# A change to a kernel

A Trainium2 kernel in raw Bass. Each change is traced through the code before it is run; then its result is given, and at the end why.

## The inputs

The reference program's inputs, by name, type and shape:

~~~text
x: float32 [8, 112, 256]
ctx_1024: float32 [8, 375, 256]
mask_1xSxS2_ik0: int32 [1, 112, 375]
mask_BxSxS2_ik1: int32 [8, 112, 375]
g_xattn: float32 [4]
g_ffn: float32 [4]
L0_xattn_qkv_w: float32 [768, 256]
L0_xattn_qkv_b: float32 [768]
L0_xattn_sa_out_w: float32 [256, 256]
L0_xattn_sa_out_b: float32 [256]
L0_xattn_in_proj_w: float32 [768, 256]
L0_xattn_in_proj_b: float32 [768]
L0_xattn_mha_out_w: float32 [256, 256]
L0_xattn_mha_out_b: float32 [256]
L0_xattn_lin1_w: float32 [1024, 256]
L0_xattn_lin1_b: float32 [1024]
L0_xattn_lin2_w: float32 [256, 1024]
L0_xattn_lin2_b: float32 [256]
L0_xattn_ln1_g: float32 [256]
L0_xattn_ln1_b: float32 [256]
L0_xattn_ln2_g: float32 [256]
L0_xattn_ln2_b: float32 [256]
L0_xattn_ln3_g: float32 [256]
L0_xattn_ln3_b: float32 [256]
L0_ffn_W_r: float32 [256, 256]
L0_ffn_W_k: float32 [256, 256]
L0_ffn_W_v: float32 [256, 256]
L0_ffn_mu_r: float32 [256]
L0_ffn_mu_k: float32 [256]
L1_xattn_Wq: float32 [256, 128]
L1_xattn_bq: float32 [128]
L1_xattn_Wk: float32 [256, 128]
L1_xattn_bk: float32 [128]
L1_xattn_Wv: float32 [256, 128]
L1_xattn_bv: float32 [128]
L1_xattn_Wo: float32 [128, 256]
L1_xattn_bo: float32 [256]
L1_ffn_gate_w: float32 [16, 256]
L1_ffn_Wg: float32 [16, 512, 256]
L1_ffn_Wu: float32 [16, 512, 256]
L1_ffn_Wd: float32 [16, 256, 512]
L1_ffn_Ws_g: float32 [512, 256]
L1_ffn_Ws_u: float32 [512, 256]
L1_ffn_Ws_d: float32 [256, 512]
L2_xattn_Wq: float32 [256, 256]
L2_xattn_bq: float32 [256]
L2_xattn_Wk: float32 [256, 256]
L2_xattn_bk: float32 [256]
L2_xattn_Wv: float32 [256, 256]
L2_xattn_bv: float32 [256]
L2_xattn_Wo: float32 [256, 256]
L2_xattn_bo: float32 [256]
L2_ffn_ln1_w: float32 [2, 256]
L2_ffn_ln1_b: float32 [2, 256]
L2_ffn_ln2_w: float32 [2, 256]
L2_ffn_ln2_b: float32 [2, 256]
L2_ffn_wq: float32 [2, 256, 256]
L2_ffn_wk: float32 [2, 256, 256]
L2_ffn_wv: float32 [2, 256, 256]
L2_ffn_wo: float32 [2, 256, 256]
L2_ffn_bq: float32 [2, 256]
L2_ffn_bk: float32 [2, 256]
L2_ffn_bv: float32 [2, 256]
L2_ffn_bo: float32 [2, 256]
L2_ffn_gate_w: float32 [2, 256, 8]
L2_ffn_gate_b: float32 [2, 8]
L2_ffn_e_w1: float32 [2, 8, 256, 1024]
L2_ffn_e_b1: float32 [2, 8, 1024]
L2_ffn_e_w2: float32 [2, 8, 1024, 256]
L2_ffn_e_b2: float32 [2, 8, 256]
L3_xattn_w_q: float32 [256, 1024]
L3_xattn_w_k: float32 [256, 1024]
L3_xattn_w_v: float32 [256, 1024]
L3_xattn_w_o: float32 [1024, 256]
L3_ffn_w_gate: float32 [1024, 256]
L3_ffn_w_up: float32 [1024, 256]
L3_ffn_w_down: float32 [256, 1024]
~~~

## The kernel

This version passes the check below. Parts that the changes do not touch are left out, as marked.

~~~python
from contextlib import ExitStack
import numpy as np
import concourse.bass as bass
from concourse import mybir
F32 = mybir.dt.float32
BF16 = mybir.dt.bfloat16
I32 = mybir.dt.int32
U32 = mybir.dt.uint32
ALU = mybir.AluOpType
ACT = mybir.ActivationFunctionType
AX_X = mybir.AxisListType.X
B, T, C = 8, 112, 256
S2 = 375
P = 128
KC = C // P
LANES = 4
ITERS = B // LANES
TOP2 = 2
PAIRS = B * TOP2
SEQ_ITEMS = LANES * TOP2
SEQ_SLOTS = 4
KEY_TILES, KEY_W = 3, S2 // 3
# ... lines 23 to 35 left out
ROWS = ["sa_b", "ln1_g", "ln1_b", "l0_bv", "l0_bo", "ln2_g", "ln2_b", "lin2_b", "ln3_g", "ln3_b",
        "l1_bv", "l1_bo", "l2_bv", "l2_bo"]
# ... lines 38 to 43 left out
        self.sem, self.base, self.times, self.lanes = sem, base, times, lanes
    def at(self, it, r=0, j=0):
        return self.sem, it * (self.times * self.lanes) + (self.base + r * self.lanes + j + 1)
# ... lines 47 to 56 left out
        sem, base = known[name]
# ... lines 58 to 61 left out
    def __init__(self, tiles, heads, d, keys, key_tiles, wq, wk, wv, bq=None, bk=None, bv=None,
                 mask=None, guard=False, masked=None, by_parity=None, q_rows=None, turned=None):
        self.tiles, self.heads, self.d, self.keys, self.key_tiles = tiles, heads, d, keys, key_tiles
# ... lines 65 to 72 left out
        self.wq, self.wk, self.wv, self.bq, self.bk, self.bv = wq, wk, wv, bq, bk, bv
# ... lines 74 to 85 left out
def flamingo(nc, A, out):
    ctx = ExitStack()
    with ctx:
        def sb(name, shape, dt=F32):
            return ctx.enter_context(nc.sbuf_tensor(name, shape, dt))
        def make(name):
            return ctx.enter_context(nc.semaphore(name))
        known = {}
        def phase(turns, one=(), lanes=LANES, **times):
            return phase_signals(known, make, turns, one, lanes, times)
        psum = ctx.enter_context(nc.psum_tensor("psum", [P, 8, 512], F32))
        bank = [psum[:, i, :] for i in range(8)]
        bank_s, bank_t = bank[0:4], bank[4:8]
        bank_bf = [b.bitcast(BF16) for b in bank]
        X = sb("x_state", [T, B, C])
# ... lines 101 to 120 left out
        parity = sb("head_parity", [P, 2])
# ... lines 122 to 124 left out
        norm0 = sb("norm_columns_l0", [P, 4, KC])
# ... lines 126 to 145 left out
        LB = 4864
        arena = sb("arena", [P, LANES * LB])
        at = {"n": 0}
# ... lines 149 to 153 left out
        def three(ap, k):
            return ap.rearrange("p (k n) -> p k n", k=k)
# ... lines 156 to 158 left out
        w_r, w_k, w_v = (three(cut(region0, 512), 2) for _ in range(3))
# ... lines 160 to 181 left out
        xn, xa, y, xT, cT, qT, kT, V, E, PT, spread, wide, ga, accs, split, E_odd = ([] for _ in range(16))
        off = {}
# ... lines 184 to 213 left out
        lanes = arena[:, :].rearrange("p (j w) -> p j w", j=LANES)
        PT_all = lanes[:, :, off["p"]:off["p"] + 4 * T]
        PT_odd = [lanes[:, :, off["w"] + 2 * T:off["w"] + 5 * T],
                  stream[:, 24 * P:24 * P + LANES * 3 * T].rearrange("p (j w) -> p j w", j=LANES)]
# ... lines 218 to 223 stand in the diff
        def pair_of(h, start, n):
            return lanes[:, 2 * h:2 * h + 2, start:start + n]
# ... lines 226 to 245 left out
        hrow = [three(arena[0:T, j * LB + n:j * LB + n + 2 * C], 2) for j in range(LANES)]
# ... lines 247 to 249 left out
        before = arena[0:T, LB + n:LB + n + T]
# ... lines 251 to 269 left out
        def col(name, i=0, n=1):
            at_ = 0
            for k, v in COLS.items():
                if k == name:
                    return cols[:, at_ + i:at_ + i + n]
                at_ += v
        def row(name, n=T):
            return rows[0:n, ROWS.index(name), :]
        def row2(l, name, n=T):
            return rows[0:n, l * len(ROWS2) + ROWS2.index(name), :]
        NORM_A, NORM_B, NORM_A2, NORM_B2 = range(4)
# ... lines 281 to 300 left out
        a0 = Attention(2, 4, 32, S2, KEY_TILES, w_q0, w_k0, w_v0, "l0_bq", "l0_bk", row("l0_bv", KEY_W),
                       mask=no_mask, masked=twice, turned=turned_wide)
        a1 = Attention(1, 1, 128, S2, KEY_TILES, w_q1, w_k1, w_v1, "l1_bq", "l1_bk", row("l1_bv", KEY_W),
                       mask=lambda j: maskb[0], guard=True, masked=twice, turned=turned_wide)
        a2 = Attention(2, 8, 16, S2, KEY_TILES, w_q2, w_k2, w_v2, "l2_bq", "l2_bk", row("l2_bv", KEY_W),
                       mask=lambda j: maskb[j], masked=twice, turned=turned_stream,
                       by_parity=V_keys, q_rows=parity_q)
# ... lines 308 to 311 left out
        a3 = Attention(8, 2, 64, S2, KEY_TILES, w_q3, w_k3, w_v3, mask=no_mask, masked=twice, turned=turned_stream)
        one = ("rstd_ready", "veps_ready")
        use = {k: n * ITERS for n, k in enumerate(("l0x", "l0f", "l1x", "rt", "l2x", "f0", "l3x", "l3f"))}
        s_xst, s_xvar, s_xveps, s_xrstd = (make(n) for n in ("x_summed", "x_var_ready", "x_veps_ready", "x_rstd_ready"))
        p_x = phase(1, x_added=1)
        p_l0x = phase(ITERS, one + ("rows_made",), **norm_counts(4), turned=3, xT_ready=3, proj_out=3, residual=2, rows_made=3, summed=1,
                      x_shifted=1, x_added=1, hid=1, hid_a=1, hid_b=1, **attn_counts(a0))
        p_l0f = phase(ITERS, one + ("mixed_prev", "mixed"), **norm_counts(1), turned=1, mixed_prev=2, mixed=2, rk=1, k_relu=1, k_sq=1, sig=1, proj_out=1, gated=1, x_added=1)
        p_l1x = phase(ITERS, one, **norm_counts(1), turned=1, xT_ready=1, proj_out=1, x_added=1,
# ... lines 321 to 323 left out
        two = dict(lanes=2)
        p_ex = phase(E1 // EX_SLOTS, gu_out=1, e_gelu=1, e_hid=1, e_out=1, e_kept=1, lanes=EX_SLOTS)
# ... lines 326 to 331 stand in the diff
            p_f.append(phase(ITERS, one + gate_steps + ("ids_ready", "cw_turned", "cwT_ready", "g_step", "hmean_sum", "hmean_ready"), **norm_counts(3 - l, 2 - 2 * l), turned=2, xT_ready=2,
                             proj_out=1, acc_kept=1, hmean_sum=l, hmean_ready=l, ids_ready=l, g_out=1, g_val=1,
                             g_maxed=1, g_step=5 + l, cw_turned=1, cwT_ready=1, cw_spread=1, b2_out=1, acc_ready=1,
                             **{n: 1 for n in gate_steps}, **attn_counts(af[l])))
        p_m.append(phase(MAX_TURNS, lanes=1, tok_turned=TOK_SLOTS, tok_xT=TOK_SLOTS, tok_h_out=2 * TOK_SLOTS,
                         tok_gelu=2 * TOK_SLOTS, tok_y_out=TOK_SLOTS, tok_y_kept=TOK_SLOTS))
        p_m.append(phase(ITERS, lanes=1, gu_out=2 * SEQ_ITEMS, e_gelu=2 * SEQ_ITEMS,
                         e_out=SEQ_ITEMS, added=SEQ_ITEMS))
        p_l3x = phase(ITERS, one, **norm_counts(1), turned=1, xT_ready=1, proj_out=1, x_added=1,
                      **attn_counts(a3))
# ... lines 342 to 387 left out
        def x_norm(v, k, p, it, dst):
            wait_first(v, s_xrstd, it + (use[k] + 1))
            for j in range(LANES):
                b = it * LANES + j
                v.tensor_scalar(dst(j), x_at(it, j), x_mean[:, bass.ds(b, 1)], x_rstd[:, bass.ds(b, 1)],
                                ALU.subtract, ALU.mult).then_inc(p["normed"].sem, 1)
        def x_stats_ahead(v, k, p, it):
            x_stats(v, it + (use[k] + 1), (ITERS - 1) - it, lambda j: p["x_added"].at(it - 1, 0, j))
        def norm_stats(v, p, it, r, src, ready=None):
# ... lines 397 to 411 left out
        def norm_apply(v, p, it, r, src, dst):
            for j in range(LANES):
                if j % 2 == 0:
                    v.wait_ge(*p["rstd_ready"].at(it, 2 * r + j // 2))
                v.tensor_scalar(dst(j), src(j), mv[:, j, 0:1], rstd[:, j:j + 1], ALU.subtract,
                                ALU.mult).then_inc(p["normed"].sem, 1)
        def keep_busy(pe, to, n):
            for _ in range(n):
                pe.matmul(to[:, 0:P], ident[:, :], ident[:, :], start=True, stop=True)
# ... lines 421 to 427 stand in the diff
                    last = pe.transpose(bank_t[j][:, c * T:(c + 1) * T], src[j][:, c * P:(c + 1) * P],
                                        ident[0:T, 0:T])
                last.then_inc(p["turned"].sem, 1)
        def keep_turned(act, p, it, r):
            for j in range(LANES):
                act.wait_ge(*p["turned"].at(it, r, j))
                act.copy(xT[j], three(bank_t[j][:, 0:2 * T], 2)).then_inc(p["xT_ready"].sem, 1)
# ... lines 435 to 443 left out
        def keep_second(act, p, it, g, b):
            for j in range(LANES):
                act.wait_ge(*p["turned"].at(it, 1, 3 if j == 2 else j))
                for c in range(KC):
                    last = act.activation(h2w[j][:, it, c * T:(c + 1) * T], turned_second(j, c), ACT.Identity,
                                          bias=b[:, c:c + 1], scale=g[:, c:c + 1])
                last.then_inc(p["xT_ready"].sem, 1)
        def matmuls(pe, dst, pairs):
            n = len(pairs)
            for i, (l, r) in enumerate(pairs):
                last = pe.matmul(dst, l, r, start=(i == 0), stop=(i == n - 1))
            return last
        Q_AT = 384
# ... lines 457 to 463 stand in the diff
                    if free is not None:
                        pe.wait_ge(*free(j))
                    pe.wait_ge(*p["xT_ready"].at(it, rx, j))
                    if keys_ready is not None:
                        pe.wait_ge(*keys_ready(it, j))
# ... lines 469 to 475 stand in the diff
                f = slice(m * P, (m + 1) * P)
# ... lines 477 to 484 left out
            def scores_of(r):
                m, s = r // a.steps, r % a.steps
                for j in range(LANES):
# ... lines 488 to 493 stand in the diff
# ... lines 494 to 548 left out
            for m in range(a.tiles):
                for s in range(a.steps):
# ... lines 551 to 579 left out
                    if not more and onto is not None:
                        for j in range(2, LANES):
                            pe.wait_ge(*p["rowmin_ready"].at(it, r, j))
                            onto(j)
# ... lines 584 to 590 stand in the diff
                    v.wait_ge(*p["kq_out"].at(it, m, j))
# ... lines 592 to 597 stand in the diff
                    last = v.tensor_scalar(qT[j][:, 0, :], ps, -a.scale, None, ALU.mult)
                elif a.paired and not a.whole_pairs:
# ... lines 600 to 654 left out
            for m in range(a.tiles):
                for s in range(a.steps):
# ... lines 657 to 677 left out
# ... lines 678 to 684 stand in the diff
                act.wait_ge(*p["kq_out"].at(it, m, j))
                if a.bk is None:
                    last = act.copy(kT[j][:, 0:a.keys], bank_s[j][:, 0:a.keys])
                else:
                    last = act.activation(kT[j][:, 0:a.keys], bank_s[j][:, 0:a.keys], ACT.Identity,
                                          bias=col(a.bk, m))
                last.then_inc(p["k_ready"].sem, 1)
# ... lines 692 to 710 left out
# ... lines 711 to 717 stand in the diff
# ... lines 718 to 735 left out
        def attend_gpsimd(g, a, p, it, between=None):
# ... lines 737 to 752 left out
        def add_on(pe, j, row_of, residual=False, more=None):
            pe.matmul(bank_s[j][0:T, 0:C], ident[0:T, 0:T], row_of, start=True, stop=False)
            if residual:
                for c in range(KC):
                    pe.matmul(bank_s[j][0:T, c * P:(c + 1) * P], xT[j][:, c, :], ident[:, :], start=False, stop=False)
            if more is not None:
                pe.matmul(bank_s[j][0:T, 0:C], ident[0:T, 0:T], more, start=False, stop=False)
        def project_out(pe, p, it, r, w, ready, onto=False, stop=True):
            for j in range(LANES):
                pe.wait_ge(*ready(j))
                n = w.shape[1]
                for c in range(n):
                    last = pe.matmul(bank_s[j][0:T, 0:C], OT[j][:, c, :], w[:, c, :], start=(c == 0 and not onto),
                                     stop=(stop and c == n - 1))
                last.then_inc(p["proj_out"].sem, 1)
        def x_at(it, j):
            return X[:, it * LANES + j, :]
        def add_gated(v, p, it, src, gate, ready):
            for j in range(LANES):
                v.wait_ge(*ready(j))
                v.scalar_tensor_tensor(x_at(it, j), src(j), gates[0:T, gate:gate + 1], x_at(it, j), ALU.mult,
                                       ALU.add).then_inc(p["x_added"].sem, 1)
# ... lines 775 to 807 left out
        def ctx_ready(which):
            return lambda it, j: (s_ctx[j], it * 16 + (ctx_turn[which] * ITERS * 16 + 16))
# ... lines 810 to 864 left out
                context("l0", 1, j, p_l0x["v_out"].at(0, a0.tiles - 1, j))
# ... lines 866 to 868 left out
                context("l1", 0, j, p_l0x["v_out"].at(1, a0.tiles - 1, j))
            for j in range(LANES):
                context("l1", 1, j, p_l1x["v_out"].at(0, a1.tiles - 1, j))
# ... lines 872 to 892 left out
                    context("l2", it, j, p_l2x["v_out"].at(0, a2.tiles - 1, j) if it else None)
# ... lines 894 to 946 left out
                context("l3", 1, j, p_l3x["v_out"].at(0, a3.tiles - 1, j))
# ... lines 948 to 977 left out
                g.tensor_tensor(made[:, 2, :], row("ln2_b"), row("lin2_b"), ALU.add).then_inc(p["rows_made"].sem, 1)
# ... lines 979 to 985 left out
                    g.tensor_tensor(xa[j], xn[j], row("ln2_g"), ALU.mult).then_inc(p["residual"].sem, 1)
                for j in range(LANES):
                    g.wait_ge(*p["residual"].at(it, 0, j))
                    g.tensor_tensor(xa[j], xa[j], made[:, 2, :], ALU.add).then_inc(p["residual"].sem, 1)
# ... lines 990 to 1082 left out
        def _(act):
            act.wait_ge(s_x, 16 * 4)
# ... lines 1085 to 1102 stand in the diff
                    for m in range(0, 4):
                        last = act.activation(OT[j][:, m, :], bank_s[j][:, m * T:(m + 1) * T], ACT.Relu,
                                              bias=col("lin1_b", m))
                    last.then_inc(p["hid_a"].sem, 1)
            for it in range(ITERS):
                p = p_l0f
                for h in range(2):
# ... lines 1110 to 1114 left out
                    last.then_inc(p["mixed_prev"].sem, 1)
                act.activation(tiny[:, 19, 0:1], one_col[0:T, :], ACT.Sigmoid)
                for j in range(LANES):
# ... lines 1118 to 1127 stand in the diff
                    act.wait_ge(*p["turned"].at(it, 0, j))
                    act.copy(rxT[j], three(bank_t[j][:, 0:2 * T], 2)).then_inc(p["xT_ready"].sem, 1)
                for j in range(LANES):
                    b = it * LANES + j
                    act.copy(xnT_all[:, :, b, :], three(bank_t[j][:, 0:2 * T], 2)).then_inc(p["xT_spread"].sem, 1)
# ... lines 1133 to 1160 left out
            act.wait_ge(s_fold, 5)
            act.copy(normf[:, :, :], three(bank[7][:, 0:8 * KC], 8)).then_inc(s_folded, 1)
            for b in range(B):
# ... lines 1164 to 1171 stand in the diff
            def keep_gate_rows(p, l, it):
                act.wait_ge(*p["cw_turned"].at(it))
                act.copy(gate_rows_all[l], three(bank[6][0:E2, 0:LANES * T], LANES)).then_inc(p["cwT_ready"].sem, 1)
# ... lines 1175 to 1189 left out
            for l in range(2):
# ... lines 1191 to 1220 left out
                with act.Fori(0, turns) as it:
                    for r in range(TOK_SLOTS):
                        if r >= 2:
                            act.wait_ge(*p_m[0]["tok_y_out"].at(it, r - 2))
                        for m in range(8):
                            if m % 4 == 0:
                                act.wait_ge(*p_m[0]["tok_h_out"].at(it, 2 * r + m // 4))
                            last = act.activation(tok_hid[r % 2][:, m * P:(m + 1) * P],
                                                  bank[r % 2 * 2 + m // 4][:, m % 4 * P:(m % 4 + 1) * P],
                                                  ACT.Gelu, bias=b1q[:, r, m:m + 1])
# ... lines 1231 to 1238 stand in the diff
                act.activation(ga[u % 4], gate_bank[u % 3][0:T, :], ACT.Relu).then_inc(p["g_relu"].sem, 1)
# ... lines 1240 to 1249 left out
            square_of(2 * UNITS - 1)
# ... lines 1251 to 1257 stand in the diff
            last.then_inc(s_wsum, 1)
            pe.wait_ge(s_wl0, 16 * 3)
            for m in range(KC):
                for c in range(KC):
# ... lines 1262 to 1267 stand in the diff
                    pe.matmul(bank[2][:, c * C:(c + 1) * C], sv_T[:, m * KC + c, :], w_so[:, m, :], start=(m == 0),
# ... lines 1269 to 1271 left out
            last.then_inc(s_fold, 1)
# ... lines 1273 to 1276 left out
            last.then_inc(s_fold, 1)
            def turn_rows_of(dst, names):
                for n, i in enumerate(names):
                    for c in range(KC):
                        k = n * KC + c
# ... lines 1282 to 1293 stand in the diff
                    pe.wait_ge(*p["xT_ready"].at(it, 0, j))
                    for c in range(KC):
# ... lines 1296 to 1308 stand in the diff
                        dst = (bank_s if m < 4 else bank_t)[j]
                        last = matmuls(pe, dst[:, m % 4 * T:(m % 4 + 1) * T],
# ... lines 1311 to 1339 stand in the diff
            for it in range(ITERS):
                for j in range(LANES):
                    pe.wait_ge(*p["normed"].at(it, 0, j))
# ... lines 1343 to 1405 left out
            for i in range(B // 2):
# ... lines 1407 to 1418 left out
                        .then_inc(p_sh["e_out"].sem, 1)
# ... lines 1420 to 1428 stand in the diff
                    pe.wait_ge(*p["g_val"].at(1, 0, LANES - 1))
# ... lines 1430 to 1457 left out
            def pair_outputs(n):
                p = p_m[1]
                _, w2 = moe_slot(n % SEQ_SLOTS)
                if n >= 2:
                    pe.wait_ge(*p["added"].at(0, n - 2))
                pe.wait_ge(*p["e_gelu"].at(0, 2 * n + 1))
                matmuls(pe, bank[4 + n % 2][0:T, 0:C],
                        [(seq_hid(n % 2)[:, m * T:(m + 1) * T], w2[:, m, :]) for m in range(8)])\
# ... lines 1466 to 1472 stand in the diff
                        last = pe.matmul(bank[7][:, j * KC + c:j * KC + c + 1], xn[j][:, c * P:(c + 1) * P],
# ... lines 1474 to 1479 left out
            for l in range(2):
                p, first, at_norm = p_f[l], (xn, y), f_norms(l)
# ... lines 1482 to 1488 stand in the diff
                                  lambda j: add_on(pe, j, row2(l, "bo"), more=accs[j][:, it, :]),
                                  None if it or l else lambda j: p_l2x["x_added"].at(ITERS - 1, 0, j))
                    project_out(pe, p, it, 0, w_f[l][3], lambda j: p["o_T"].at(it, af[l].tiles - 1), onto=True)
                    if l == 1:
                        turn_second(it)
                        pe.wait_ge(*p["hmean_ready"].at(it))
                        for j in range(LANES):
                            last = matmuls(pe, bank[7][0:T, 256 + j * E2:256 + (j + 1) * E2],
                                           [(hmean[:, 1, j, c:c + 1].broadcast_to([P, T]), w_f[1][4][:, c, :])
# ... lines 1498 to 1504 stand in the diff
                                [(xT[j][:, c, :], w_f[l][4][:, c, :]) for c in range(KC)]).then_inc(p["g_out"].sem, 1)
# ... lines 1506 to 1593 left out
# ... lines 1594 to 1602 stand in the diff
# ... lines 1603 to 1630 left out
                    .then_inc(p["proj_out"].sem, 1)
# ... lines 1632 to 1660 left out
# ... lines 1661 to 1670 stand in the diff
            v.wait_ge(s_wsum, 1)
# ... lines 1672 to 1697 stand in the diff
                        v.wait_ge(*p["residual"].at(it, 1, j))
                        v.tensor_tensor(y[j], bank_s[j][0:T, 0:C], xa[j], ALU.add).then_inc(p["summed"].sem, 1)
                        wait_first(v, *p["summed"].at(it, 0, j))
# ... lines 1701 to 1704 left out
                def scaled_of(h):
                    for j in range(2 * h, 2 * h + 2):
                        v.wait_ge(*p["var_ready"].at(it, 2, j))
                        v.scalar_tensor_tensor(y[j], y[j], mv[:, j, 0:1], made[:, 0, :], ALU.subtract,
                                               ALU.mult).then_inc(p["normed"].sem, 1)
                def added_of(h):
                    v.wait_ge(*p["rstd_ready"].at(it, 4 + h))
                    for j in range(2 * h, 2 * h + 2):
                        v.wait_ge(*p["normed"].at(it, 4 if it == ITERS - 1 else 3, j))
# ... lines 1714 to 1750 stand in the diff
            for it in range(ITERS):
                p = p_l1x
# ... lines 1753 to 1759 stand in the diff
                add_gated(v, p, it, lambda j: bank_s[j][0:T, 0:C], 1, lambda j: p["proj_out"].at(it, 0, j))
# ... lines 1761 to 1812 left out
                                           ALU.mult, ALU.add).then_inc(p_sh["added"].sem, 1)
# ... lines 1814 to 1822 left out
                                    ALU.mult).then_inc(p["normed"].sem, 1)
            v.wait_ge(*end["sh"])
            for it in range(ITERS):
# ... lines 1826 to 1829 left out
                for j in range(LANES):
                    v.wait_ge(s_maskl[j], it * 16 + 16)
# ... lines 1832 to 1838 stand in the diff
                add_gated(v, p, it, lambda j: bank_s[j][0:T, 0:C], 2, lambda j: p["proj_out"].at(it, 0, j))
# ... lines 1840 to 1914 left out
                                    ALU.mult).then_inc(p["normed"].sem, 1)
# ... lines 1916 to 1937 left out
                                       ALU.mult, ALU.add).then_inc(p_m[1]["added"].sem, 1)
# ... lines 1939 to 2055 left out
            def round_x(it):
                v.wait_ge(*p_l3f["tiny_done"].at(0, 5 * it + 3))
                for j in range(LANES):
                    v.tensor_scalar(x_steps[it][j], x_rows[it][j], tinies[it][:, 3, j:j + 1], ROUND, ALU.mult, ALU.add)\
                        .then_inc(p_l3f["rows_step"].sem, 1)
            def quantize_x(it):
                for j in range(LANES):
                    v.wait_ge(*p_l3f["rows_step"].at(0, 0, X_ROUND_AT[it] + j))
                    if it:
                        v.wait_ge(*p_l3f["turned"].at(0, 0, j))
                    v.tensor_scalar(qx[j], x_steps[it][j], ROUND, 127.0, ALU.subtract, ALU.min)\
                        .then_inc(p_l3f["quantized"].sem, 1)
# ... lines 2068 to 2112 left out
            def add_ffn(it, j):
                v.wait_ge(*p_l3f["proj_out"].at(it, 0, j))
                v.scalar_tensor_tensor(x_at(it, j), down_bank[0:T, 0:C], tinies[it][:, 13, j:j + 1], x_at(it, j), ALU.mult,
                                       ALU.add).then_inc(p_l3f["x_added"].sem, 1)
            v.wait_ge(s_gadd, B)
            for it in range(ITERS):
                p = p_l3x
                if it:
                    x_norm(v, "l3x", p, it, lambda j: xn[j])
# ... lines 2122 to 2128 stand in the diff
                add_gated(v, p, it, lambda j: bank_s[j][0:T, 0:C], 3, lambda j: p["proj_out"].at(it, 0, j))
# ... lines 2130 to 2259 left out
~~~

## The check

Each version is built for the chip and then run in the instruction-level simulator with its race detector on. The run must end, and the outputs must be finite and agree with the reference within bounds. A version can fail by a data race, a semaphore race, a deadlock, NaN or inf, wrong values, a read of memory that it has not written, or a refusal by the build. The simulator fills memory that was never written with NaN and refuses most reads of bytes that still belong to an earlier tile.

## Change 1, to the kernel above

~~~diff
--- before.py
+++ after.py
@@ -218,6 +218,7 @@
         inv_all, OT_all = lanes[:, :, off["n"]:off["n"] + T], lanes[:, :, off["w"]:off["w"] + 8 * T]
         V_keys = [three(stream[:, j * 6 * P:(j + 1) * 6 * P], 2) for j in range(LANES)]
         V_rows = [three(w[:, 768:1024], 2) for w in wide]
+        sig_rows = [k[0:T, 0:C] for k in kT]
         first_rows = [stream[0:T, j * C:(j + 1) * C] for j in range(LANES)]
         sv_T = three(stream[:, 7168:7680], 4)
         made = three(stream[0:T, 6144:6912], 3)
@@ -326,6 +327,8 @@
         p_sh = phase(B // 2, gu_out=1, e_gelu=1, e_hid=1, e_out=1, added=1, **two)
         p_l2x = phase(ITERS, one, **norm_counts(1), turned=1, xT_ready=1, proj_out=1, x_added=1,
                       mask_ready=1, **attn_counts(a2))
+        keys_l0, keys_l1, keys_l2, keys_l3 = [[phase(1, ("keys_out",), keys_out=n)["keys_out"] for _ in range(k)]
+                                              for n, k in ((LANES, ITERS), (2, 1), (2, 1), (2, 1))]
         p_f, p_m = [], []
         gate_steps = ("g_top", "g_topf", "g_diff", "g_exp", "g_cw")
         for l in range(2):
@@ -421,7 +424,7 @@
         def turn(pe, p, it, r, rn, src, idle=0, free=None):
             keep_busy(pe, bank_t[3], idle)
             for j in range(LANES):
-                if free is not None:
+                if free is not None and free(j) is not None:
                     pe.wait_ge(*free(j))
                 pe.wait_ge(*p["normed"].at(it, rn, j))
                 for c in range(KC):
@@ -457,7 +460,25 @@
         turned_inv, outs = bank[6], bank[7]
         def value_bank(j):
             return bank[4 + j % 2]
-        def attend_tensor(pe, a, p, it, rx, keys_of, keys_ready, onto=None, free=None):
+        def keys_bank(j):
+            return bank[7 - j % 2]
+        def keys_ahead(pe, a, p, it, js, keys_ready, keys_out):
+            for j in js:
+                pe.wait_ge(*keys_ready(it, j))
+                if j >= 2:
+                    pe.wait_ge(*p["k_ready"].at(it, 0, j - 2))
+                matmuls(pe, keys_bank(j)[:, 0:a.keys], [(a.wk[:, c, 0:P], cT[j][:, c, :]) for c in range(KC)])\
+                    .then_inc(keys_out.sem, 1)
+        def keep_keys_ahead(act, a, p, it, js, keys_out):
+            for j in js:
+                act.wait_ge(*keys_out.at(0, j))
+                if a.bk is None:
+                    last = act.copy(kT[j][:, 0:a.keys], keys_bank(j)[:, 0:a.keys])
+                else:
+                    last = act.activation(kT[j][:, 0:a.keys], keys_bank(j)[:, 0:a.keys], ACT.Identity,
+                                          bias=col(a.bk, 0))
+                last.then_inc(p["k_ready"].sem, 1)
+        def attend_tensor(pe, a, p, it, rx, keys_of, keys_ready, onto=None, free=None, ahead=0):
             def keys_queries(m, j):
                 f = slice(m * P, (m + 1) * P)
                 if m == 0:
@@ -469,7 +490,8 @@
                 else:
                     pe.wait_ge(*p["rowmin_ready"].at(it, m * a.steps - 1, j))
                 k = keys_of(j)
-                matmuls(pe, bank_s[j][:, 0:a.keys], [(a.wk[:, c, f], k[:, c, :]) for c in range(KC)])
+                if m or j >= ahead:
+                    matmuls(pe, bank_s[j][:, 0:a.keys], [(a.wk[:, c, f], k[:, c, :]) for c in range(KC)])
                 matmuls(pe, bank_s[j][:, Q_AT:Q_AT + T], [(a.wq[:, c, f], xT[j][:, c, :]) for c in range(KC)])\
                     .then_inc(p["kq_out"].sem, 1)
             def values_of(m, j):
@@ -488,6 +510,8 @@
                     rows = a.rows(s, j)
                     if s == 0:
                         pe.wait_ge(*p["q_ready"].at(it, m, j))
+                        if m == 0 and j < ahead:
+                            pe.wait_ge(*p["k_ready"].at(it, 0, j))
                     else:
                         pe.wait_ge(*p["rowmin_ready"].at(it, r - 1, j))
                     if a.whole_pairs:
@@ -584,7 +608,7 @@
                     if more:
                         values_of(m + 1, 2)
                         values_of(m + 1, 3)
-        def attend_vector(v, a, p, it, between=None):
+        def attend_vector(v, a, p, it, between=None, ahead=0):
             def keep_q(m, j):
                 ps, b = bank_s[j][:, Q_AT:Q_AT + T], None if a.bq is None else col(a.bq, m)
                 if a.whole_pairs:
@@ -592,6 +616,8 @@
                     for e in range(2):
                         v.tensor_scalar(split[j][:, e, :], bank_s[j][:, 0:T], col(a.bk, m), parity[:, e:e + 1],
                                         ALU.add, ALU.mult)
+                elif m == 0 and j < ahead:
+                    v.wait_ge(*p["kq_out"].at(it, m, j))
                 else:
                     v.wait_ge(*p["k_ready"].at(it, m, j))
                 if b is None:
@@ -678,7 +704,7 @@
                     if more:
                         keep_v(m + 1, 2)
                         keep_v(m + 1, 3)
-        def attend_scalar(act, a, p, it):
+        def attend_scalar(act, a, p, it, ahead=0):
             def keep_k(m, j):
                 if a.whole_pairs:
                     return
@@ -711,7 +737,7 @@
             def keep_sums(m):
                 act.wait_ge(*p["rinv_out"].at(it, m))
                 act.copy(inv_all, three(turned_inv[:, 0:LANES * T], LANES)).then_inc(p["rinv_T"].sem, 1)
-            for j in range(LANES):
+            for j in range(ahead, LANES):
                 keep_k(0, j)
             for m in range(a.tiles):
                 for s in range(a.steps):
@@ -1085,18 +1111,23 @@
             act.activation(gates[:, :], gates[:, :], ACT.Tanh).then_inc(s_folded, 1)
             act.wait_ge(s_fold, 1)
             act.copy(sv_T, three(bank[1], 4)).then_inc(s_folded, 1)
+            keep_turned(act, p_l0x, 0, 0)
             act.wait_ge(s_fold, 2)
             act.copy(w_sv, three(bank[2], 2)).then_inc(s_folded, 1)
             act.wait_ge(s_fold, 3)
             act.copy(rows[0:T, 0, :], bank[3][0:T, 0:C]).then_inc(s_folded, 1)
-            act.wait_ge(s_fold, 4)
-            act.copy(norm0[:, :, :], three(bank[1][:, 0:4 * KC], 4)).then_inc(s_folded, 1)
             for it in range(ITERS):
                 p = p_l0x
-                keep_turned(act, p, it, 0)
+                if it:
+                    keep_keys_ahead(act, a0, p, it, range(2), keys_l0[it])
+                    keep_turned(act, p, it, 0)
+                else:
+                    act.wait_ge(s_fold, 4)
+                    act.copy(norm0[:, :, :], three(bank[5][:, 256:256 + 4 * KC], 4)).then_inc(s_folded, 1)
+                keep_keys_ahead(act, a0, p, it, range(2 if it else 0, LANES), keys_l0[it])
                 act.wait_ge(s_folded, 5)
                 keep_turned_affine(act, p, it, 1, norm0[:, 0, :], norm0[:, 1, :])
-                attend_scalar(act, a0, p, it)
+                attend_scalar(act, a0, p, it, ahead=LANES)
                 keep_turned_affine(act, p, it, 2, norm0[:, 2, :], norm0[:, 3, :])
                 for j in range(LANES):
                     act.wait_ge(*p["hid"].at(it, 0, j))
@@ -1118,10 +1149,12 @@
                     act.wait_ge(*p["rk"].at(it, 0, j))
                     act.activation(V[j][:, 0:2, 0:T], three(bank_t[j][:, 0:2 * T], 2), ACT.Relu)\
                         .then_inc(p["k_relu"].sem, 1)
-                    act.activation(y[j], bank_s[j][0:T, 0:C], ACT.Sigmoid).then_inc(p["sig"].sem, 1)
+                    act.activation(sig_rows[j], bank_s[j][0:T, 0:C], ACT.Sigmoid).then_inc(p["sig"].sem, 1)
             for it in range(ITERS):
+                if it:
+                    keep_keys_ahead(act, a1, p_l1x, it, range(2), keys_l1[0])
                 keep_turned(act, p_l1x, it, 0)
-                attend_scalar(act, a1, p_l1x, it)
+                attend_scalar(act, a1, p_l1x, it, ahead=2 if it else 0)
             p = p_rt
             for it in range(ITERS):
                 for j in range(LANES):
@@ -1164,8 +1197,10 @@
                 act.wait_ge(*p_sh["gu_out"].at(b // 2, 0, b % 2))
                 act.activation(hbuf[b % 2], bank[3 * (b % 2)][:, 0:4 * T], ACT.Gelu).then_inc(p_sh["e_gelu"].sem, 1)
             for it in range(ITERS):
+                if it:
+                    keep_keys_ahead(act, a2, p_l2x, it, range(2), keys_l2[0])
                 keep_turned(act, p_l2x, it, 0)
-                attend_scalar(act, a2, p_l2x, it)
+                attend_scalar(act, a2, p_l2x, it, ahead=2 if it else 0)
             def gate_exp(p, it):
                 act.wait_ge(*p["g_diff"].at(it))
                 act.activation(tiny[:, 1, :], tiny[:, 0, :], ACT.Exp).then_inc(p["g_exp"].sem, 1)
@@ -1231,8 +1266,10 @@
                             if m % 4 == 3:
                                 last.then_inc(p_m[0]["tok_gelu"].sem, 1)
             for it in range(ITERS):
+                if it:
+                    keep_keys_ahead(act, a3, p_l3x, it, range(2), keys_l3[0])
                 keep_turned(act, p_l3x, it, 0)
-                attend_scalar(act, a3, p_l3x, it)
+                attend_scalar(act, a3, p_l3x, it, ahead=2 if it else 0)
             p = p_l3f
             def relu_of(u):
                 act.wait_ge(*p["g_u_out"].at(0, 0, u))
@@ -1251,7 +1288,7 @@
         @block.tensor
         def _(pe):
             pe.wait_ge(s_x, 16 * 4)
-            pe.wait_ge(s_set, 2)
+            pe.wait_ge(s_set, 1)
             for e in range(2):
                 last = pe.matmul(bank[0][:, e * P:(e + 1) * P], parity[:, e:e + 1].broadcast_to([P, P]), ident[:, :],
                                  start=True, stop=True)
@@ -1262,6 +1299,7 @@
                     last = pe.transpose(bank[1][:, (m * KC + c) * P:(m * KC + c + 1) * P], w_sv[:, c, m * P:(m + 1) * P],
                                         ident[:, :])
             last.then_inc(s_fold, 1)
+            turn(pe, p_l0x, 0, 0, 0, xn)
             pe.wait_ge(s_folded, 2)
             for c in range(KC):
                 for m in range(KC):
@@ -1282,12 +1320,13 @@
                         last = pe.matmul(dst[:, k:k + 1], rows[0:1, i, c * P:(c + 1) * P], one_col[0:1, 0:1], start=True,
                                          stop=True)
                 last.then_inc(s_fold, 1)
-            pe.wait_ge(s_half, 3)
-            turn_rows_of(bank[1], (ROWS.index("ln1_g"), ROWS.index("ln1_b"), ROWS.index("ln2_g"), ROWS.index("ln2_b")))
+            pe.wait_ge(s_folded, 4)
+            pe.wait_ge(s_set, 4)
             for it in range(ITERS):
                 p = p_l0x
-                turn(pe, p, it, 0, 0, xn, 8)
-                pe.wait_ge(s_folded, 5)
+                if it:
+                    keys_ahead(pe, a0, p, it, range(2), ctx_ready("l0"), keys_l0[it])
+                    turn(pe, p, it, 0, 0, xn, 0, lambda j: p["k_ready"].at(it, 0, 1) if j == 2 else None)
                 for j in range(LANES):
                     add_on(pe, j, row("sa_b"))
                 for j in range(LANES):
@@ -1296,13 +1335,20 @@
                         last = pe.matmul(bank_s[j][0:T, 0:C], xT[j][:, c, :], w_sv[:, c, :], start=False,
                                          stop=(c == KC - 1))
                     last.then_inc(p["proj_out"].sem, 1)
-                turn(pe, p, it, 1, 1, xn, 14)
-                pe.wait_ge(s_wl3, 16 * 3)
+                if it == 0:
+                    pe.wait_ge(s_half, 3)
+                    turn_rows_of(bank[5][:, 256:256 + 4 * KC], (ROWS.index("ln1_g"), ROWS.index("ln1_b"),
+                                                               ROWS.index("ln2_g"), ROWS.index("ln2_b")))
+                    pe.wait_ge(s_wl3, 16 * 3)
+                keys_ahead(pe, a0, p, it, range(2 if it else 0, LANES), ctx_ready("l0"), keys_l0[it])
+                if it == 0:
+                    pe.wait_ge(s_folded, 5)
+                turn(pe, p, it, 1, 1, xn, 0, lambda j: p["k_ready"].at(it, 0, LANES - 1) if j == 2 else None)
                 attend_tensor(pe, a0, p, it, 1, lambda j: cT[j], ctx_ready("l0"),
-                              lambda j: add_on(pe, j, row("l0_bo"), residual=True))
+                              lambda j: add_on(pe, j, row("l0_bo"), residual=True), ahead=LANES)
                 pe.wait_ge(s_wo0, 16 * 10)
                 project_out(pe, p, it, 1, w_o0, lambda j: p["o_T"].at(it, a0.tiles - 1), onto=True)
-                turn(pe, p, it, 2, 2, xn, 14)
+                turn(pe, p, it, 2, 2, xn, 6)
                 for j in range(LANES):
                     pe.wait_ge(*p["xT_ready"].at(it, 2, j))
                     for m in range(8):
@@ -1311,29 +1357,37 @@
                                        [(w_l1[:, c, m * P:(m + 1) * P], xT[j][:, c, :]) for c in range(KC)])
                     last.then_inc(p["hid"].sem, 1)
                 pe.wait_ge(*p["hid_b"].at(it, 0, LANES - 1))
+                if it == ITERS - 1:
+                    turn(pe, p_l0f, 0, 0, -1, xn)
                 project_out(pe, p, it, 2, w_l2, lambda j: p["hid_a"].at(it, 0, j))
-            for it in range(ITERS):
-                p = p_l0f
-                turn(pe, p, it, 0, 0 if it else -1, xn, 8 if it else 0)
-                if it == 0:
-                    pe.wait_ge(*p_l0x["summed"].at(ITERS - 1, 0, LANES - 1))
-                keep_busy(pe, bank_s[3], 10)
+            p = p_l0f
+            def mixed_products(it):
                 for j in range(LANES):
                     pe.wait_ge(*p["mixed"].at(it, j // 2))
+                    pe.wait_ge(*(p["gated"].at(0, 0, j) if it else p_l0x["summed"].at(ITERS - 1, 0, j)))
                     mr, mk = qT[j], three(PT[j][:, 0:2 * T], 2)
                     matmuls(pe, bank_s[j][0:T, 0:C], [(mr[:, c, :], w_r[:, c, :]) for c in range(KC)])
                     for m in range(KC):
                         last = matmuls(pe, bank_t[j][:, m * T:(m + 1) * T],
                                        [(w_k[:, c, m * P:(m + 1) * P], mk[:, c, :]) for c in range(KC)])
                     last.then_inc(p["rk"].sem, 1)
-                pe.wait_ge(*p["sig"].at(it, 0, LANES - 1))
-                project_out(pe, p, it, 0, w_v, lambda j: p["k_sq"].at(it, 0, j))
+            mixed_products(0)
+            pe.wait_ge(*p["k_relu"].at(0, 0, 0))
+            keep_busy(pe, bank_t[0], 8)
+            turn(pe, p, 1, 0, 0, xn, 0, lambda j: p["k_relu"].at(0, 0, j))
+            pe.wait_ge(*p["sig"].at(0, 0, LANES - 1))
+            project_out(pe, p, 0, 0, w_v, lambda j: p["k_sq"].at(0, 0, j))
+            mixed_products(1)
+            pe.wait_ge(*p["sig"].at(1, 0, LANES - 1))
+            project_out(pe, p, 1, 0, w_v, lambda j: p["k_sq"].at(1, 0, j))
             for it in range(ITERS):
                 p = p_l1x
-                turn(pe, p, it, 0, 0, xn, 8 if it else 0)
+                if it:
+                    keys_ahead(pe, a1, p, it, range(2), ctx_ready("l1"), keys_l1[0])
+                turn(pe, p, it, 0, 0, xn, 0, (lambda j: p["k_ready"].at(it, 0, 1) if j == 2 else None) if it else None)
                 attend_tensor(pe, a1, p, it, 0, lambda j: cT[j], ctx_ready("l1"),
                               lambda j: add_on(pe, j, row("l1_bo")),
-                              None if it else lambda j: p_l0f["gated"].at(ITERS - 1, 0, j))
+                              None if it else lambda j: p_l0f["gated"].at(ITERS - 1, 0, j), ahead=2 if it else 0)
                 project_out(pe, p, it, 0, w_o1, lambda j: p["o_T"].at(it, a1.tiles - 1), onto=True)
             pe.wait_ge(s_wl1, 16 * 13)
             p = p_rt
@@ -1420,9 +1474,12 @@
                 pe.wait_ge(*p_sh["added"].at(i, 0, 1))
             for it in range(ITERS):
                 p = p_l2x
-                turn(pe, p, it, 0, 0, xn if it else first_rows, 5 if it else 0)
+                if it:
+                    keys_ahead(pe, a2, p, it, range(2), ctx_ready("l2"), keys_l2[0])
+                turn(pe, p, it, 0, 0, xn if it else first_rows, 0,
+                     (lambda j: p["k_ready"].at(it, 0, 1) if j == 2 else None) if it else None)
                 attend_tensor(pe, a2, p, it, 0, lambda j: cT[j], ctx_ready("l2"),
-                              lambda j: add_on(pe, j, row("l2_bo")))
+                              lambda j: add_on(pe, j, row("l2_bo")), ahead=2 if it else 0)
                 project_out(pe, p, it, 0, w_o2, lambda j: p["o_T"].at(it, a2.tiles - 1), onto=True)
             def add_gate_bias(p, l, it):
                 if it == 0:
@@ -1466,7 +1523,7 @@
                     .then_inc(p["e_out"].sem, 1)
             def turn_second(it):
                 p = p_f[1]
-                keep_busy(pe, bank_t[3], 14)
+                keep_busy(pe, bank_t[3], 6)
                 for j in range(LANES):
                     pe.wait_ge(*p["normed"].at(0, NORM_A2 + it, j))
                     for c in range(KC):
@@ -1482,7 +1539,7 @@
                 if l == 1:
                     pe.wait_ge(s_wf1, 80)
                 for it in range(ITERS):
-                    turn(pe, p, it, 0, (at_norm[NORM_A + it]) - it * p["normed"].times, first[it], 0 if it else ([0, 45][l]),
+                    turn(pe, p, it, 0, (at_norm[NORM_A + it]) - it * p["normed"].times, first[it], 0 if it else ([0, 32][l]),
                          (lambda j: p["xT_ready"].at(0, 1, 3 if j == 2 else j) if l == 1 and j < 3
                           else p["g_val"].at(0, 0, j)) if it else None)
                     attend_tensor(pe, af[l], p, it, 0, lambda j: xT[j], None,
@@ -1498,7 +1555,7 @@
                                             for c in range(KC)])
                         last.then_inc(p["g_out"].sem, LANES)
                         continue
-                    turn(pe, p, it, 1, (at_norm[NORM_A2 + it]) - it * p["normed"].times, [h[:, it, :] for h in hrow], 14)
+                    turn(pe, p, it, 1, (at_norm[NORM_A2 + it]) - it * p["normed"].times, [h[:, it, :] for h in hrow], 6)
                     for j in range(LANES):
                         pe.wait_ge(*p["xT_ready"].at(it, 1, j))
                         matmuls(pe, bank_t[j][0:T, 2 * T:2 * T + E2],
@@ -1594,9 +1651,12 @@
             pe.wait_ge(s_wl3, 112)
             for it in range(ITERS):
                 p = p_l3x
-                turn(pe, p, it, 0, 0, xn if it else [a[:, 0, :] for a in accs], 12 if it else 0,
-                     None if it else lambda j: p_m[1]["added"].at(0, ITERS * SEQ_ITEMS - 2 + min(j, 1)))
-                attend_tensor(pe, a3, p, it, 0, lambda j: cT[j], ctx_ready("l3"))
+                if it:
+                    keys_ahead(pe, a3, p, it, range(2), ctx_ready("l3"), keys_l3[0])
+                turn(pe, p, it, 0, 0, xn if it else [a[:, 0, :] for a in accs], 0,
+                     (lambda j: p["k_ready"].at(it, 0, 1) if j == 2 else None) if it
+                     else lambda j: p_m[1]["added"].at(0, ITERS * SEQ_ITEMS - 2 + min(j, 1)))
+                attend_tensor(pe, a3, p, it, 0, lambda j: cT[j], ctx_ready("l3"), ahead=2 if it else 0)
                 if it:
                     turn_quantized(0)
                 project_out(pe, p, it, 0, w_o3, lambda j: p["o_T"].at(it, a3.tiles - 1))
@@ -1661,10 +1721,11 @@
         def _(v):
             v.wait_ge(s_x, 16 * 4)
             x_stats(v, use["l0x"], 0)
+            v.tensor_reduce(parity[:, :], col("head_rows", 0, 8).rearrange("p (n k) -> p k n", k=2), AX_X, ALU.add)\
+                .then_inc(s_set, 1)
+            x_norm(v, "l0x", p_l0x, 0, lambda j: xn[j])
             v.tensor_copy(ident_bf[:, :], ident[:, :]).then_inc(p_x["x_added"].sem, LANES)
             v.tensor_scalar(omu[:, :], col("mu_r", 0, 4), -1.0, 1.0, ALU.mult, ALU.add).then_inc(s_set, 1)
-            v.tensor_reduce(parity[:, :], col("head_rows", 0, 8).rearrange("p (n k) -> p k n", k=2), AX_X, ALU.add)\
-                .then_inc(s_set, 1)
             v.wait_ge(s_half, 3)
             v.wait_ge(s_set, 2)
             v.tensor_scalar(parity_q[:, :], parity[:, :], -a2.scale, None, ALU.mult).then_inc(s_set, 1)
@@ -1672,26 +1733,35 @@
             v.tensor_copy(parity_row[:, :, :], three(bank[0][:, 0:2 * P], 2)).then_inc(s_set, 1)
             v.wait_ge(s_folded, 1)
             v.wait_ge(s_raw3, 16)
+            def mix_rows(it, h):
+                v.wait_ge(*p_l0f["mixed_prev"].at(it, h))
+                for i in range(4):
+                    last = v.scalar_tensor_tensor(
+                        pair_of(h, (off["q"] if i < 2 else off["p"]) + i % 2 * T, T),
+                        psum[:, 4 + 2 * h:6 + 2 * h, i % 2 * T:(i % 2 + 1) * T], col("mu_r", i),
+                        pair_of(h, off["e"] + i * T, T), ALU.mult, ALU.add)
+                last.then_inc(p_l0f["mixed"].sem, 1)
             for it in range(ITERS):
                 p = p_l0x
-                x_norm(v, "l0x", p, it, lambda j: xn[j])
+                if it:
+                    x_norm(v, "l0x", p, it, lambda j: xn[j])
                 x_stats_ahead(v, "l0x", p, it)
                 norm_stats(v, p, it, 0, lambda j: bank_s[j][0:T, 0:C], lambda j: p["proj_out"].at(it, 0, j))
                 norm_apply(v, p, it, 0, lambda j: bank_s[j][0:T, 0:C], lambda j: xn[j])
-                attend_vector(v, a0, p, it)
+                attend_vector(v, a0, p, it, ahead=LANES)
                 norm_stats(v, p, it, 1, lambda j: bank_s[j][0:T, 0:C], lambda j: p["proj_out"].at(it, 1, j))
                 norm_apply(v, p, it, 1, lambda j: bank_s[j][0:T, 0:C], lambda j: xn[j])
                 for j in range(LANES):
+                    if j == 2 and it == ITERS - 1:
+                        v.memset(lanes[:, :, off["e"]:off["e"] + 4 * T].rearrange("p j (i t) -> p j i t", t=T)[:, :, :, 0:1],
+                                 0.0).then_inc(s_set, LANES)
+                        v.wait_ge(*p["residual"].at(it, 0, LANES - 1))
+                        x_norm(v, "l0f", p_l0f, 0, lambda j: xn[j])
                     v.wait_ge(*p["hid"].at(it, 0, j))
                     for m in range(4, 8):
                         last = v.tensor_scalar(OT[j][:, m, :], bank_t[j][:, (m - 4) * T:(m - 3) * T],
                                                col("lin1_b", m), 0.0, ALU.add, ALU.max)
                     last.then_inc(p["hid_b"].sem, 1)
-                if it == ITERS - 1:
-                    v.memset(lanes[:, :, off["e"]:off["e"] + 4 * T].rearrange("p j (i t) -> p j i t", t=T)[:, :, :, 0:1], 0.0)\
-                        .then_inc(s_set, LANES)
-                    v.wait_ge(*p["residual"].at(it, 0, LANES - 1))
-                    x_norm(v, "l0f", p_l0f, 0, lambda j: xn[j])
                 def sums_of(h):
                     for j in range(2 * h, 2 * h + 2):
                         v.wait_ge(*p["proj_out"].at(it, 2, j))
@@ -1714,37 +1784,39 @@
                         v.wait_ge(*p["x_shifted"].at(it, 0, j))
                         v.scalar_tensor_tensor(x_at(it, j), y[j], rstd[:, j:j + 1], x_at(it, j), ALU.mult,
                                                ALU.add).then_inc(p["x_added"].sem, 1)
+                if it == ITERS - 1:
+                    v.wait_ge(s_set, 4 + LANES)
+                    mix_rows(0, 0)
+                    mix_rows(0, 1)
                 sums_of(0)
                 scaled_of(0)
                 sums_of(1)
                 added_of(0)
                 scaled_of(1)
                 added_of(1)
-            v.wait_ge(s_set, 4 + LANES)
-            for it in range(ITERS):
-                p = p_l0f
-                if it:
-                    x_norm(v, "l0f", p, it, lambda j: xn[j])
-                x_stats_ahead(v, "l0f", p, it)
-                for h in range(2):
-                    v.wait_ge(*p["mixed_prev"].at(it, h))
-                    for i in range(4):
-                        last = v.scalar_tensor_tensor(
-                            pair_of(h, (off["q"] if i < 2 else off["p"]) + i % 2 * T, T),
-                            psum[:, 4 + 2 * h:6 + 2 * h, i % 2 * T:(i % 2 + 1) * T], col("mu_r", i),
-                            pair_of(h, off["e"] + i * T, T), ALU.mult, ALU.add)
-                    last.then_inc(p["mixed"].sem, 1)
-                for j in range(LANES):
-                    v.wait_ge(*p["k_relu"].at(it, 0, j))
+            def square_keys(it):
+                for j in range(LANES):
+                    v.wait_ge(*p_l0f["k_relu"].at(it, 0, j))
                     v.tensor_tensor(OT[j][:, 0:2, :], V[j][:, 0:2, 0:T], V[j][:, 0:2, 0:T], ALU.mult)\
-                        .then_inc(p["k_sq"].sem, 1)
-                if it == ITERS - 1:
-                    x_norm(v, "l1x", p_l1x, 0, lambda j: xn[j])
-                for j in range(LANES):
-                    v.wait_ge(*p["proj_out"].at(it, 0, j))
-                    v.wait_ge(*p["sig"].at(it, 0, j))
-                    v.tensor_tensor(xa[j], y[j], bank_s[j][0:T, 0:C], ALU.mult).then_inc(p["gated"].sem, 1)
-                add_gated(v, p, it, lambda j: xa[j], 4, lambda j: p["gated"].at(it, 0, j))
+                        .then_inc(p_l0f["k_sq"].sem, 1)
+            def gate_values(it):
+                for j in range(LANES):
+                    v.wait_ge(*p_l0f["proj_out"].at(it, 0, j))
+                    v.wait_ge(*p_l0f["sig"].at(it, 0, j))
+                    v.tensor_tensor(xa[j], sig_rows[j], bank_s[j][0:T, 0:C], ALU.mult).then_inc(p_l0f["gated"].sem, 1)
+            p = p_l0f
+            x_stats_ahead(v, "l0f", p, 0)
+            square_keys(0)
+            x_norm(v, "l0f", p, 1, lambda j: xn[j])
+            mix_rows(1, 0)
+            gate_values(0)
+            mix_rows(1, 1)
+            add_gated(v, p, 0, lambda j: xa[j], 4, lambda j: p["gated"].at(0, 0, j))
+            x_stats_ahead(v, "l0f", p, 1)
+            square_keys(1)
+            x_norm(v, "l1x", p_l1x, 0, lambda j: xn[j])
+            gate_values(1)
+            add_gated(v, p, 1, lambda j: xa[j], 4, lambda j: p["gated"].at(1, 0, j))
             v.wait_ge(s_const, 16 * 6)
             v.tensor_scalar(maskb[0], maskb[0].bitcast(I32), 0.0, BIG, ALU.is_equal, ALU.mult).then_inc(s_set, 1)
             v.wait_ge(s_set, 5 + LANES)
@@ -1753,7 +1825,7 @@
                 if it:
                     x_norm(v, "l1x", p, it, lambda j: xn[j])
                 x_stats_ahead(v, "l1x", p, it)
-                attend_vector(v, a1, p, it)
+                attend_vector(v, a1, p, it, ahead=2 if it else 0)
                 if it == ITERS - 1:
                     v.wait_ge(*p["o_T"].at(it, a1.tiles - 1))
                     x_norm(v, "rt", p_rt, 0, lambda j: xn_all[:, j, :])
@@ -1832,7 +1904,7 @@
                     v.tensor_scalar(maskb[j], maskb[j].bitcast(I32), 0.0, BIG, ALU.is_equal, ALU.mult)\
                         .then_inc(p["mask_ready"].sem, 1)
                 v.wait_ge(*p["mask_ready"].at(it, 0, LANES - 1))
-                attend_vector(v, a2, p, it)
+                attend_vector(v, a2, p, it, ahead=2 if it else 0)
                 if it == ITERS - 1:
                     v.wait_ge(*p["o_T"].at(it, a2.tiles - 1))
                     norm_twice(p_f[0], 0, xn, range(LANES))
@@ -2122,7 +2194,7 @@
                 x_stats_ahead(v, "l3x", p, it)
                 if it:
                     attend_vector(v, a3, p, it, {4: lambda: normalize_x(0), 6: lambda: largest_x(0), 8: lambda: scale_x(0),
-                                                 10: lambda: round_x(0), 12: lambda: quantize_x(0)})
+                                                 10: lambda: round_x(0), 12: lambda: quantize_x(0)}, ahead=2)
                     keep_quantized(0)
                 else:
                     attend_vector(v, a3, p, it)
~~~

### Trace

1. Hunks in order.
 - `sig_rows`: a view of `kT[j][0:T, 0:C]`.
 - `keys_l0..keys_l3`: new `keys_out` counts, one lane.
 - `turn`: `free(j)` may be None.
 - `keys_bank`, `keys_ahead`, `keep_keys_ahead`: banks 7 and 6, `kT`, `k_ready`.
 - `ahead` in the three attend functions.
 - ACT: early `keep_turned`, `norm0` from bank 5, sigmoid into `sig_rows`, ahead calls in l0, l1, l2, l3.
 - PE: `s_set` 1, early turn, new fold order, l0f unrolled, idle counts.
 - DVE: parity and `x_norm` first, `mix_rows(0)` before the sums, l0f unrolled.

2. `keys_out` counts. With lanes=1, `at(0, j)` gives base+j+1. If each phase's base follows the last, as the at() formula needs, the bases are l0 0 and 4, l1 8, l2 10, l3 12. PE increments in exactly that order: 4, 4, 2, 2, 2. In l0 it=1 the split `range(2)` then `range(2, 4)` reaches 6 and then 8. ACT runs the same two ranges in the same order, so each wait has one meaning.

3. Startup set counts. `parity` now gives `s_set` 1 and PE waits 1 before reading it; `omu` gives 2, `parity_q` 3, `parity_row` 4. DVE waits 2 before `parity_q`. Could the swap hurt a hidden reader of `omu` that waits for 1? That line is not printed, so it is not counted.

4. Startup cycle? PE: transposes into bank 1, `s_fold` 1, then `turn` waiting `normed`. DVE reaches `x_norm` after `x_stats` and parity only; `s_xrstd` comes from its stats chain, whose helper lines are left out. ACT: gates (1), `sv_T` (2), then `keep_turned`, then `w_sv`. PE asks `s_folded` 2 only after `turn`, and ACT gave 2 before `keep_turned`. No cycle among the printed lines. `x_added` from `ident_bf` is needed only by `x_stats_ahead`, later.

5. Does `add_on` overwrite bank 0 before `parity_row` is read, now that the `s_folded` 5 wait moved? PE has `pe.wait_ge(s_set, 4)`, and that fourth increment is the read of bank 0. Banks 1, 2 and 3 are released by `s_folded` 4, which also makes `w_sv` and row 0 visible.

6. `norm0` in bank 5, columns 256 to 263 (4*KC = 8). Bank 5 also carried the lane 1 turn, read by ACT. PE passed `xT_ready.at(0, 0, j)` for all four lanes in the projection loop, so that read is over. The later turn into bank 5 comes after `pe.wait_ge(s_folded, 5)`, the copy itself. The Trainium skill's PSUM page says two engines in one bank and quadrant collide even at different columns; both sides are ordered here.

7. l0 keys, it=0: lanes 0 to 3 use banks 7, 6, 7, 6. Lane 2 waits `k_ready` of lane 0, lane 3 of lane 1. The turn at r=1 writes banks 4 and 5 freely, and at j=2 waits `k_ready.at(it, 0, 3)`, so banks 6 and 7 are drained. `w_k0` is covered by `s_wl3`, now ahead of the keys. At it=1, `hid_b` of the last lane released banks 6 and 7; lanes 2 and 3 go after `xT_ready` of all lanes.

8. Skipped keys and the query. With `ahead`, bank_s[j] holds only the query at 384..495. DVE waits `kq_out` instead of `k_ready`; may ACT read the same bank then? ACT's `keep_k(0, j)` starts at `ahead`, so no. The old implied chain from `q_ready` to keys is lost, but scores add `pe.wait_ge(*p["k_ready"].at(it, 0, j))`. m=1 keeps the old path, with `k_ready` counts 5 to 8 of the trip.

9. l1, l2, l3 at it=1. Banks 6 and 7 last held `turned_inv` and `outs`. PE's `project_out` of it=0 waited `o_T`, which needs both. The turn at j=2 waits `k_ready.at(1, 0, 1)`. `kT` was last read by PE scores issued before these matmuls; the tensor-engine page of the Trainium skill has matmuls complete in program order, so `keys_out` covers the write by ACT. Lanes 2 and 3 follow the old route with counts 3 and 4. a3 has no bias and takes the copy branch.

10. `x_norm` for l0f at j==2 of the `hid_b` loop overwrites `xn` earlier. The turn r=2 for all lanes precedes the first `hid`, and DVE has waited `hid` of lane 0; gpsimd's reads are covered by `residual.at(it, 0, 3)`. The increments still precede `scaled_of`, matching `normed` r=-1 and the value 4. `s_set` reaches 8.

11. Turn of l0f before the FFN projection. bank_t is free after `hid_b` lane 3. DVE then waits `mixed_prev(0, h)`; ACT gets there after `hid_a`, and `turned` needs only `normed` and `hid_b`, both already issued. No cycle. `mix_rows(0)` writes q and p regions while `xa` and `y` are still to be used; whether they share bytes lies in the left-out layout. `before`-the-sums order is thus the one placement that cannot be closed from print.

12. `mixed_products(0)` writes bank_s[j] after `summed(1, 0, j)`, DVE's read of that bank, and bank_t[j] after `mixed`. ACT's sigmoid may now run while `y[j]` feeds `scaled_of`; it goes to `kT` rather than `y`, so that conflict is removed. PE scores on `kT` finished long before.

13. l0f it=1. The turn waits `k_relu(0, 0, j)`, and `keep_busy` on bank 4 waits lane 0's. `x_norm` for it=1 follows `square_keys(0)`, and the PE turn is before `project_out(0)`, so DVE's `mix_rows(1, 0)` can be met before `gate_values(0)`. `qT` and `PT` are overwritten after all `k_relu(0)`, hence after `rk(0)`. `mixed` totals 1, 2, 3, 4, as `at(it, h)` asks.

14. `mixed_products(1)` waits `gated(0, 0, j)`: bank_s[j] and `sig_rows[j]` have been read, so sigmoid(1) may write after `rk(1)`. `V` is free since the square precedes `gated`. `OT` is rewritten by `square_keys(1)` after DVE waited `proj_out(0)`.

15. From l0f into l1: keys of l1 it=0 go to `kT` after `kq_out`, where PE waited `gated(1, 0, j)`; sigmoid's last reader is therefore past. `x_stats_ahead(1)` follows `add_gated(0)`, and `normed` totals are unchanged at 8 for l0f.

16. Weighing: every printed removed wait has a replacement. The riskiest new access is the sigmoid into `kT` beside running DVE work, closed by `gated(0, 0, j)` in `mixed_products`. The residue is hidden arena layout and startup helpers. The forecast is a pass.

Verdict before the run: it passes the check (chance of passing: 77 in 100).

### Result

The version passed the check. It also gave the right result on a Trainium2 chip.

## Why change 1 passed

A near version failed with a data race:

~~~text
PsumBankConflict: PSUM bank conflict (core 0): PE WRITE(psum) and the earlier DVE READ(psum) both use PSUM bank 0, partitions 0-31, and nothing orders them: the earlier instruction is DVE instruction #19 and engine PE is only synchronized with DVE instructions through #15.
Prior Instruction I-13072 : DVE TensorCopy wait:S[weights_sum_out]>=1 out=[dt.float32@column_parity_set:[[256, 128], [1, 256]]] in=[dt.float32@psum_set:[[4096, 128], [1, 256]]]  update:S[vector_constants_set]++1
[cut]
~~~

From that version to this one:

~~~diff
--- before.py
+++ after.py
@@ -1322,4 +1322,5 @@
                 last.then_inc(s_fold, 1)
             pe.wait_ge(s_folded, 4)
+            pe.wait_ge(s_set, 4)
             for it in range(ITERS):
                 p = p_l0x
@@ -1372,5 +1373,6 @@
                     last.then_inc(p["rk"].sem, 1)
             mixed_products(0)
-            keep_busy(pe, bank_t[0][:, 2 * T:2 * T + P], 8)
+            pe.wait_ge(*p["k_relu"].at(0, 0, 0))
+            keep_busy(pe, bank_t[0], 8)
             turn(pe, p, 1, 0, 0, xn, 0, lambda j: p["k_relu"].at(0, 0, j))
             pe.wait_ge(*p["sig"].at(0, 0, LANES - 1))
~~~

The place where the near version broke is PSUM bank 0 at startup. PE puts two 128-column products there, and DVE reads them in `v.tensor_copy(parity_row[:, :, :], three(bank[0][:, 0:2 * P], 2))`. PE's next write to bank 0 is lane 0's `add_on(pe, j, row("sa_b"))`.

In the kernel before the change DVE issued that copy before `x_norm` for `p_l0x`, so PE's wait on `normed` inside `turn` also covered the copy. The change moves `x_norm` to just after the `parity` reduction, ahead of the copy, so `normed` no longer implies it. `s_folded` counts ACT instructions, and none of the printed ones waits for this copy.

The added `pe.wait_ge(s_set, 4)` restores the order. The increments are `parity` 1, `omu` 2, `parity_q` 3 and `parity_row` 4, and the fourth fires when the read completes.

The near version lacks that line. Its other difference, `keep_busy` without the `k_relu` wait, writes bank 4 and so is not the fault reported. Its message names a PE write against DVE TensorCopy I-13072, whose input is 256 columns of `psum_set` and whose output is `column_parity_set`, in bank 0, with PE synchronized with DVE only through #15 while the copy is #19. The PE instruction is not named; it is likely the first `add_on`. The rule, from the message and the Trainium skill's PSUM page, is that two engines on one bank and quadrant must be ordered.

The trace in hindsight. The forecast was right. Step 5 decided it: it asked whether `add_on` overwrites bank 0 before `parity_row` is read, and closed that with `s_set` 4, the very line the near version lacks. It tied the question to the moved `s_folded` 5 wait and did not say why the line became necessary, namely that `x_norm` now precedes the copy on DVE. Step 3 (hidden readers of `omu`), step 4 (the stats helpers), step 9 (how `o_T` covers banks 6 and 7) and step 11 (whether the q and p regions share bytes with `xa` or `y`) rested on left-out lines. The pass leaves no reported fault there in the simulated run, and the chip run gave the right result. Step 16 ranked the sigmoid into `kT` as riskiest; the near version's run shows bank 0 breaking.

To carry over. When an instruction whose semaphore another engine waits on is moved earlier in its queue, list the instructions it used to follow and check that the other engine still waits for each PSUM read among them before it rewrites that bank.
